# A change to a kernel

A Trainium2 kernel in Tile. Each change is traced through the code before it is run; then its result is given, and at the end why.

## The inputs

From the reference program:

~~~python
kernel_name = 'mk_prb_d1_jaxref_r8_d2275f'
_drawn_inputs = setup_inputs
def setup_inputs(seed: int=0):
    np.random.seed(seed)
    _w = jnp.asarray
    def _L0_attn_setup():
        import jax, jax.numpy as jnp
        import numpy as np
        B, S, E, H = (2, 256, 128, 8)
        DH = E // H
        F = DH // 2
        key = jax.random.key(seed)
        ks = jax.random.split(key, 7)
        sc = E ** (-0.5)
        return {'x': jax.random.normal(ks[0], (B, S, E), dtype=jnp.float32), 'Wq': jax.random.normal(ks[1], (E, E), dtype=jnp.float32) * sc, 'Wk': jax.random.normal(ks[2], (E, E), dtype=jnp.float32) * sc, 'Wv': jax.random.normal(ks[3], (E, E), dtype=jnp.float32) * sc, 'norm_w': jnp.ones((H, DH), dtype=jnp.float32), 'Wo': jax.random.normal(ks[4], (E, E), dtype=jnp.float32) * sc, 'bo': jnp.zeros((E,), dtype=jnp.float32), 'diff_weight': jnp.float32(0.2)}
    _L0_attn_in = _L0_attn_setup()
    def _L0_ffn_setup():
        import jax, jax.numpy as jnp
        import numpy as np
        D_MODEL, FF_DIM = (128, 256)
        N_SHARED, N_ROUTED, TOP_K = (1, 8, 2)
        BATCH, SEQ = (2, 256)
        key = jax.random.key(seed)
        ks = jax.random.split(key, 8)
        init = lambda k, shape: jax.random.normal(k, shape, jnp.float32) * 0.02
        x = jax.random.normal(ks[0], (BATCH, SEQ, D_MODEL), jnp.float32)
        Wg = init(ks[1], (D_MODEL, N_ROUTED))
        Ws1 = init(ks[2], (D_MODEL, FF_DIM))
        Ws3 = init(ks[3], (D_MODEL, FF_DIM))
        Ws2 = init(ks[4], (FF_DIM, D_MODEL))
        We1 = init(ks[5], (N_ROUTED, D_MODEL, FF_DIM))
        We3 = init(ks[6], (N_ROUTED, D_MODEL, FF_DIM))
        We2 = init(ks[7], (N_ROUTED, FF_DIM, D_MODEL))
        return {'x': x, 'Wg': Wg, 'Ws1': Ws1, 'Ws3': Ws3, 'Ws2': Ws2, 'We1': We1, 'We3': We3, 'We2': We2}
    _L0_ffn_in = _L0_ffn_setup()
    _d = {'L0_attn_x': _L0_attn_in['x'], 'L0_attn_Wq': _L0_attn_in['Wq'], 'L0_attn_Wk': _L0_attn_in['Wk'], 'L0_attn_Wv': _L0_attn_in['Wv'], 'L0_attn_norm_w': _L0_attn_in['norm_w'], 'L0_attn_Wo': _L0_attn_in['Wo'], 'L0_attn_bo': _L0_attn_in['bo'], 'L0_attn_diff_weight': _L0_attn_in['diff_weight'], 'L0_ffn_Wg': _L0_ffn_in['Wg'], 'L0_ffn_Ws1': _L0_ffn_in['Ws1'], 'L0_ffn_Ws3': _L0_ffn_in['Ws3'], 'L0_ffn_Ws2': _L0_ffn_in['Ws2'], 'L0_ffn_We1': _L0_ffn_in['We1'], 'L0_ffn_We3': _L0_ffn_in['We3'], 'L0_ffn_We2': _L0_ffn_in['We2']}
    _x0 = _d['L0_attn_x']
    _d['L0_attn_x'] = jax.random.normal(jax.random.fold_in(jax.random.key(seed), 1), (8, 512, 128), dtype=_x0.dtype)
    del _x0
    return _d
def setup_inputs(seed=0):
    import zlib
    import numpy as np
    out = dict(_drawn_inputs(seed))
    spreads = {'L0_attn_norm_w': (1.0, 0.2), 'L0_attn_bo': (0.0, 0.1)}
    factors = {'L0_ffn_Wg': 8.0,
     'L0_ffn_Ws1': 8.0,
     'L0_ffn_Ws3': 8.0,
     'L0_ffn_Ws2': 8.0,
     'L0_ffn_We1': 8.0,
     'L0_ffn_We3': 8.0,
     'L0_ffn_We2': 8.0}
    for name, (base, spread) in spreads.items():
        noise = np.random.default_rng([zlib.crc32(name.encode()), seed]).standard_normal(out[name].shape)
        drawn = base * np.exp(spread * noise) if base else spread * noise
        out[name] = jnp.asarray(drawn.astype(out[name].dtype))
    for name, factor in factors.items():
        out[name] = (out[name] * factor).astype(out[name].dtype)
    return out
~~~

## The kernel

This version passes the check below. Parts that the changes do not touch are left out, as marked.

~~~python
from contextlib import ExitStack
import concourse.bass as bass
import concourse.tile as tile
from concourse import mybir
from concourse.ap import dram_disjoint_views
from concourse.masks import make_identity, make_upper_triangular
from concourse._compat import with_exitstack
F32 = mybir.dt.float32
F32R = mybir.dt.float32r
I32 = mybir.dt.int32
AF = mybir.ActivationFunctionType
ALU = mybir.AluOpType
AX = mybir.AxisListType
PSUM = bass.MemoryType.PSUM
P = 128
H, DH, F = 8, 16, 8
LN_EPS = 1e-05
RMS_EPS = 1.1920928955078125e-07
TOP_K, N_SHARED = 2, 1
HH = 2 * H
STACK = 4 * F
SHIFT = STACK
WHOLE = 64
# ... lines 24 to 43 left out
):
    nc = tc.nc
    B, S, E = x.shape
    NT = S // P
    NE, _, FF = We1.shape
    NF = FF // P
    OUT_SCALE = 0.5 / (N_SHARED + TOP_K)
    TILES = B * NT
    BLOCKS = TOP_K * TILES + NE
    QUAD = 4
    QUADS = BLOCKS // QUAD
    assert BLOCKS % QUAD == 0
    const = ctx.enter_context(tc.tile_pool(name="const", bufs=1))
    p1 = ctx.enter_context(tc.tile_pool(name="p1", bufs=1))
    p2 = ctx.enter_context(tc.tile_pool(name="p2", bufs=2))
    p3 = ctx.enter_context(tc.tile_pool(name="p3", bufs=3))
    p4 = ctx.enter_context(tc.tile_pool(name="p4", bufs=4))
    p8 = ctx.enter_context(tc.tile_pool(name="p8", bufs=8))
    p9 = ctx.enter_context(tc.tile_pool(name="p9", bufs=9))
    ps_1 = ctx.enter_context(tc.tile_pool(name="ps_1", bufs=1, space=PSUM))
    ps_3 = ctx.enter_context(tc.tile_pool(name="ps_3", bufs=3, space=PSUM))
    dram = ctx.enter_context(tc.tile_pool(name="dram", bufs=1, space=bass.MemoryType.DRAM))
    def small_psum(name):
        return ps_3.tile([P, S], F32, tag="mm", name=name)
    def load_x(b, name, queue=nc.sync):
        xt = p9.tile([P, NT, E], F32, tag="x", name=f"{name}_{b}")
        queue.dma_start(out=xt, in_=x[b].rearrange("(p t) e -> p t e", t=NT))
        return xt
    xn = {0: load_x(0, "xn")}
    w_raw = const.tile([P, 4, E], F32, name="w_raw")
# ... lines 74 to 77 left out
    ident = const.tile([P, P], F32, name="ident")
    make_identity(nc, ident)
    minus_half = const.tile([P, NT], F32, name="minus_half")
    nc.gpsimd.memset(minus_half, -0.5)
    zeros = const.tile([P, E], F32, name="zeros")
    nc.gpsimd.memset(zeros, 0.0)
    ones = const.tile([P, TILES * NE], F32, name="ones")
    wg = const.tile([P, NE], F32, name="wg")
    nc.sync.dma_start(out=wg, in_=Wg)
    LONG = H * S
    noughts = dram.tile([2, LONG], F32, name="noughts")
    dw = const.tile([P, 1], F32, name="dw")
    nw = const.tile([P, 1], F32, name="nw")
    bo_b = const.tile([P, E], F32, name="bo_b")
    s1 = const.tile([P, FF], F32, name="s1")
    s3 = const.tile([P, FF], F32, name="s3")
    s2 = const.tile([P, NF, E], F32, name="s2")
    def later_loads():
        nc.sync.dma_start(
            out=noughts.rearrange("a (p e) -> (a p) e", e=2 * LONG // P), in_=zeros[:, : 2 * LONG // P]
        )
        nc.sync.dma_start(out=dw, in_=diff_weight.partition_broadcast(P))
        nc.sync.dma_start(out=nw, in_=norm_w.rearrange("h (e o) -> (h e) o", o=1))
        nc.sync.dma_start(out=bo_b, in_=bo.partition_broadcast(P))
        nc.sync.dma_start(out=s1, in_=Ws1)
        nc.sync.dma_start(out=s3, in_=Ws3)
        nc.sync.dma_start(out=s2, in_=Ws2.rearrange("(c p) d -> p c d", p=P))
        nc.sync.dma_start(out=results[TOP_K * T + BLOCKS * P :, :], in_=zeros[0:1, :])
    WIDE = 2 * FF + NF * E
    experts = dram.tile([NE * P, WIDE], F32, name="experts")
    T = B * S
    tokens = dram.tile([T, E], F32, name="tokens")
    results = dram.tile([TOP_K * T + BLOCKS * P + 1, E], F32, name="results")
    rev = const.tile([P, NE], F32, name="rev")
# ... lines 112 to 114 left out
    for i in range(2):
        vals.append(const.tile([P, NT, H, 32], F32, name=f"vals{i}"))
        qst.append(const.tile([P, H, S], F32R, name=f"qst{i}"))
        kst.append(const.tile([P, H, S], F32R, name=f"kst{i}"))
    nc.vector.memset(kst[0].bitcast(F32), 1.0)
    nc.gpsimd.memset(qst[0].bitcast(F32), 0.0)
    def later_constants():
        nc.gpsimd.memset(ones, 1.0)
        for e in range(NE):
            nc.gpsimd.memset(rev[:, e : e + 1], float(NE - e))
        for v in vals:
            nc.gpsimd.memset(v, 1.0)
    state = {b: {} for b in range(B)}
    gate = const.tile([P, TILES, NE], F32, name="gate")
    def norm(b):
        xt = xn[b]
        stats = p2.tile([P, NT, 6], F32, tag="stats", name=f"stats_{b}")
        both = p2.tile([P, NT, 2], F32, tag="both", name=f"both_{b}")
# ... lines 133 to 136 left out
        rstd = p2.tile([P, NT], F32, tag="rstd", name=f"rstd_{b}")
# ... lines 138 to 145 left out
    def keep_tokens(b):
        nc.sync.dma_start(
            out=tokens[b * S : (b + 1) * S, :].rearrange("(p t) e -> p t e", t=NT), in_=xn[b]
        )
    def turn(b):
        px = small_psum(f"px_{b}")
        for t in range(NT):
            nc.tensor.transpose(px[:, t * P : (t + 1) * P], xn[b][:, t, :], ident)
        xnT = p3.tile([P, S], F32, tag="xnT", name=f"xnT_{b}")
        return xnT, px
    pg = ps_1.tile([P, TILES * NE], F32, tag="av", name="pg")
    def gates(b, xnT):
        for t in range(NT):
            i = b * NT + t
            nc.tensor.matmul(
                pg[:, i * NE : (i + 1) * NE], xnT[:, t * P : (t + 1) * P], wg, start=True, stop=True
            )
    share = const.tile([P, TOP_K, TILES], F32, name="share")
    weights_at = const.tile([P, BLOCKS], mybir.dt.uint32, name="weights_at")
    tokens_at = const.tile([P, BLOCKS], mybir.dt.uint32, name="tokens_at")
    results_at = const.tile([P, BLOCKS], mybir.dt.uint32, name="results_at")
    slot_share = const.tile([P, BLOCKS], F32, name="slot_share")
    def route():
        numbers, row, own, spare = (counted[n] for n in ("numbers", "row", "own", "spare"))
        wide = [P, TILES, NE]
        def temp(name, shape=wide):
            return const.tile(shape, F32, name=name)
        place = const.tile([P, TOP_K, TILES], I32, name="place")
        yield 0, 0
        yield "late"
        nc.vector.tensor_scalar(gate, gate, 1.0, None, ALU.add)
        nc.vector.reciprocal(gate, gate)
        rest, at = temp("rest"), temp("at")
        picked = temp("picked", [P, TOP_K, TILES, NE])
        first = temp("first", [P, TILES])
        left = gate
        for k in range(TOP_K):
            top = share[:, k, :]
            nc.vector.tensor_reduce(top, left, AX.X, ALU.max)
            nc.vector.tensor_tensor(at, left, top.unsqueeze(2).to_broadcast(wide), ALU.is_equal)
            nc.vector.tensor_tensor(at, at, rev.unsqueeze(1).to_broadcast(wide), ALU.mult)
            nc.vector.tensor_reduce(first, at, AX.X, ALU.max)
            nc.vector.tensor_tensor(
                picked[:, k], at, first.unsqueeze(2).to_broadcast(wide), ALU.is_equal
            )
            if k == 0:
                nc.vector.scalar_tensor_tensor(rest, picked[:, 0], -2.0, gate, ALU.mult, ALU.add)
                left = rest
                yield 0, 0
                yield "late"
        nc.vector.tensor_tensor(at, picked[:, 0], picked[:, 1], ALU.add)
        yield 0.9, 1
        flat = at.rearrange("p t e -> p (t e)")
        pc = small_psum("pc")
        n = TILES * NE
        nc.tensor.matmul(pc[:, :n], before, flat, start=True, stop=True)
        nc.tensor.matmul(pc[:, n : 2 * n], ones[:, :P], flat, start=True, stop=True)
        yield "soon"
        total = temp("total", [P, TILES])
        nc.vector.tensor_tensor(total, share[:, 0, :], share[:, 1, :], ALU.add)
        nc.vector.reciprocal(total, total)
        for k in range(TOP_K):
            nc.vector.scalar_tensor_tensor(
                share[:, k, :], share[:, k, :], OUT_SCALE, total, ALU.mult, ALU.mult
            )
        yield "late"
        counts = temp("counts", [P, NE, TILES])
        nc.vector.tensor_copy(
            counts, pc[:, n : 2 * n].rearrange("p (t e) -> p e t", e=NE)
        )
        ends = p2.tile([P, NE, TILES], F32, tag="h", name="ends")
        nc.vector.tensor_tensor_scan(
# ... lines 218 to 220 left out
            0.0,
            ALU.mult,
            ALU.add,
        )
        nc.vector.tensor_tensor(counts, ends, counts, ALU.subtract)
        begin = temp("begin", [P, NE])
        nc.vector.tensor_copy(begin, counts[:, :, 0])
        count = temp("count", [P, NE])
        nc.vector.tensor_tensor(count, ends[:, :, TILES - 1], begin, ALU.subtract)
        steps = temp("steps", [P, TILES])
        nc.vector.tensor_scalar(steps, numbers[:, :TILES], float(P), None, ALU.mult)
        full = rest.rearrange("p t e -> p (t e)").rearrange("p (e t) -> p e t", e=NE)
        nc.vector.tensor_tensor(
            full,
            count.unsqueeze(2).to_broadcast([P, NE, TILES]),
            steps.unsqueeze(1).to_broadcast([P, NE, TILES]),
            ALU.is_gt,
        )
        used = temp("used", [P, NE])
        nc.vector.tensor_reduce(used, full, AX.X, ALU.add)
        behind = temp("behind", [P, NE])
        nc.vector.tensor_tensor_scan(behind, ones[:, :NE], used, 0.0, ALU.mult, ALU.add)
        yield 0, 0
        yield "late"
        past = p2.tile([P, BLOCKS, NE - 1], F32, tag="th", name="past")
        nc.vector.tensor_tensor(
            past,
            numbers[:, :BLOCKS].unsqueeze(2).to_broadcast([P, BLOCKS, NE - 1]),
            behind[:, : NE - 1].unsqueeze(1).to_broadcast([P, BLOCKS, NE - 1]),
            ALU.is_ge,
        )
        owner = temp("owner", [P, BLOCKS])
        nc.vector.tensor_reduce(owner, past, AX.X, ALU.add)
        nc.vector.tensor_scalar(owner, owner, float(P), row, ALU.mult, ALU.add)
        nc.vector.tensor_copy(weights_at, owner)
        nc.vector.tensor_tensor(behind, behind, used, ALU.subtract)
        nc.vector.scalar_tensor_tensor(behind, behind, float(P), begin, ALU.mult, ALU.subtract)
        nc.vector.tensor_tensor(
            counts, counts, behind.unsqueeze(2).to_broadcast([P, NE, TILES]), ALU.add
        )
        nc.vector.tensor_tensor(
            at,
            counts.rearrange("p e t -> p t e"),
            pc[:, :n].rearrange("p (t e) -> p t e", e=NE),
            ALU.add,
        )
        yield 0, 0
        yield "late"
        for k in range(TOP_K):
            nc.vector.tensor_tensor(picked[:, k], picked[:, k], at, ALU.mult)
            nc.vector.tensor_reduce(first, picked[:, k], AX.X, ALU.add)
            nc.vector.tensor_copy(place[:, k, :], first)
        part = const.tile([P, TOP_K, TILES], I32, name="part")
        nc.vector.tensor_scalar(part, place, 7, None, ALU.logical_shift_right)
        block = temp("block", [P, TOP_K, TILES])
        nc.vector.tensor_copy(block, part)
        nc.vector.tensor_scalar(part, place, P - 1, None, ALU.bitwise_and)
        inner = temp("inner", [P, TOP_K, TILES])
        nc.vector.tensor_copy(inner, part)
        pi = small_psum("pi")
        GROUP = 4
        groups = [(k, g) for k in range(TOP_K) for g in range(0, TILES, GROUP)]
        size = [P, GROUP, BLOCKS]
        begun = 0
        def count_in(here, what):
            nonlocal begun
            for t in range(GROUP):
                nc.tensor.matmul(
                    pi[:, : 2 * BLOCKS],
                    here[:, t, :],
                    what[:, t].rearrange("p i j -> p (i j)"),
                    start=(begun == 0),
                    stop=(begun == TOP_K * TILES - 1),
                )
                begun += 1
        def ones_of(k, g):
            gs = slice(g, g + GROUP)
            here = p2.tile([P, GROUP, P], F32, tag="th", name=f"here_{k}_{g}")
            nc.vector.tensor_tensor(
                here,
                numbers[:, :P].unsqueeze(1).to_broadcast([P, GROUP, P]),
                inner[:, k, gs].unsqueeze(2).to_broadcast([P, GROUP, P]),
                ALU.is_equal,
            )
            what = p2.tile([P, GROUP, 2, BLOCKS], F32, tag="h", name=f"what_{k}_{g}")
            nc.vector.tensor_tensor(
                what[:, :, 1],
                numbers[:, :BLOCKS].unsqueeze(1).to_broadcast(size),
                block[:, k, gs].unsqueeze(2).to_broadcast(size),
                ALU.is_equal,
            )
            for i, v in enumerate((own, share)):
                nc.vector.tensor_tensor(
                    what[:, :, i],
                    what[:, :, 1],
                    v[:, k, gs].unsqueeze(2).to_broadcast(size),
                    ALU.mult,
                )
            return here, what
        def ones_aside(k, g):
            here, what = (p8.tile([P, WIDE], F32, tag="w", name=f"{n}_{k}_{g}") for n in ("here", "what"))
            here = here[:, : GROUP * P].rearrange("p (t s) -> p t s", s=P)
            what = what[:, : GROUP * 2 * BLOCKS].rearrange("p (t i j) -> p t i j", i=2, j=BLOCKS)
            for t in range(GROUP):
                at_t = slice(g + t, g + t + 1)
                nc.gpsimd.tensor_scalar(
                    here[:, t, :], numbers, inner[:, k, at_t], None, ALU.is_equal
                )
                for i, v in enumerate((own, share)):
                    nc.gpsimd.tensor_scalar(
                        what[:, t, i],
                        numbers[:, :BLOCKS],
                        block[:, k, at_t],
                        v[:, k, at_t],
                        ALU.is_equal,
                        ALU.mult,
                    )
            return here, what
        ready = []
        aside = []
        pairs = [groups[i : i + 5] for i in range(0, len(groups), 5)]
        for some in pairs:
            aside.append(ones_aside(*some[0]))
            for group in some[1:]:
                ready.append(ones_of(*group))
                yield 0.5, 0
                count_in(*ready.pop(0))
                yield "late"
            yield 0.5, 0
            count_in(*aside.pop(0))
            yield "late"
        nc.vector.tensor_copy(slot_share, pi[:, BLOCKS : 2 * BLOCKS])
        mine = temp("mine", [P, BLOCKS])
        nc.vector.tensor_copy(mine, pi[:, :BLOCKS])
        other = temp("other", [P, BLOCKS])
        nc.vector.tensor_scalar(other, mine, float(T), float(-T), ALU.is_gt, ALU.mult)
        nc.vector.scalar_tensor_tensor(other, mine, -1.0, other, ALU.add, ALU.add)
        nc.vector.tensor_scalar(tokens_at, other, 0.0, None, ALU.max)
        nc.vector.tensor_scalar(other, mine, 0.5, None, ALU.is_lt)
        nc.vector.tensor_tensor(other, other, spare, ALU.mult)
        nc.vector.scalar_tensor_tensor(results_at, mine, -1.0, other, ALU.add, ALU.add)
    blocks, done = {}, {}
    results_of = []
    stored = set()
    combined = []
    def prepare_dram():
        nc.gpsimd.dma_start(out=experts[:, 0:FF], in_=We1.rearrange("e p f -> (e p) f"))
        nc.gpsimd.dma_start(out=experts[:, FF : 2 * FF], in_=We3.rearrange("e p f -> (e p) f"))
        wide = experts.rearrange("(e p) f -> e p f", p=P)
        for c in range(NF):
            nc.gpsimd.dma_start(
                out=wide[:, :, 2 * FF + c * E : 2 * FF + (c + 1) * E],
                in_=We2[:, c * P : (c + 1) * P, :],
            )
    def fetch(q):
        xq = p2.tile([P, QUAD, E], F32, tag="xq", name=f"xq_{q}")
        ws = []
        blocks[q] = xq, ws
        for n in range(QUAD):
            yield 0, 0
            yield "late"
            w = p8.tile([P, WIDE], F32, tag="w", name=f"w_{q}_{n}")
            j = q * QUAD + n
            nc.gpsimd.indirect_dma_start(
                out=xq[:, n, :],
                out_offset=None,
                in_=tokens[:, :],
                in_offset=bass.IndirectOffsetOnAxis(ap=tokens_at[:, j : j + 1], axis=0),
            )
            nc.gpsimd.indirect_dma_start(
                out=w,
                out_offset=None,
                in_=experts[:, :],
                in_offset=bass.IndirectOffsetOnAxis(ap=weights_at[:, j : j + 1], axis=0),
            )
            ws.append(w)
    def swiglu(products, tag, name):
        yield 1.75, 2
        ph, pl = products()
        yield "soon"
        th = p2.tile([P, S], F32, tag="th", name=f"th_{name}")
        nc.scalar.activation(th, ph, AF.Tanh, scale=0.5)
        nc.vector.scalar_tensor_tensor(th, th, 1.0, ph, ALU.add, ALU.mult)
        yield "late"
        h = p2.tile([P, S], F32, tag=tag, name=f"h_{name}")
        nc.vector.tensor_tensor(h, th, pl, ALU.mult)
        return h
    def expert(q):
        yield 0.45, 1
        xq, ws = blocks.pop(q)
        px = small_psum(f"pxq_{q}")
        for n in range(QUAD):
            nc.tensor.transpose(px[:, n * P : (n + 1) * P], xq[:, n, :], ident)
        yield "late"
        xT = p2.tile([P, S], F32, tag="xT", name=f"xT_{q}")
        nc.scalar.copy(xT, px)
        hs = []
        for c in range(NF):
            def products():
                pair = []
                for i in range(2):
                    ph = small_psum(f"ph_{q}_{c}_{i}")
                    for n in range(QUAD):
                        ns = slice(n * P, (n + 1) * P)
                        f = i * FF + c * P
                        nc.tensor.matmul(
                            ph[:, ns], ws[n][:, f : f + P], xT[:, ns], start=True, stop=True
                        )
                    pair.append(ph)
                return pair
            hs.append((yield from swiglu(products, "h", f"{q}_{c}")))
        yield 1.8, 1
        py = small_psum(f"py_{q}")
        for n in range(QUAD):
            ns = slice(n * P, (n + 1) * P)
            for c in range(NF):
                f = 2 * FF + c * E
                nc.tensor.matmul(
                    py[:, ns], hs[c][:, ns], ws[n][:, f : f + E], start=(c == 0), stop=(c == NF - 1)
                )
        yield "late"
        y = p2.tile([P, QUAD, E], F32, tag="y", name=f"y_{q}")
        for n in range(QUAD):
            j = q * QUAD + n
            nc.scalar.activation(
                y[:, n, :],
                py[:, n * P : (n + 1) * P],
                AF.Identity,
                scale=slot_share[:, j : j + 1],
            )
        done[q] = y
    def store(q):
        if not results_of:
            results_of.extend(dram_disjoint_views(results[:, :], BLOCKS))
        for n in range(QUAD):
            yield 0, 0
            yield "late"
            y = done[q]
            if n == QUAD - 1:
                stored.add(q)
            j = q * QUAD + n
            nc.gpsimd.indirect_dma_start(
                out=results_of[j],
                out_offset=bass.IndirectOffsetOnAxis(ap=results_at[:, j : j + 1], axis=0),
                in_=y[:, n, :],
                in_offset=None,
            )
    def settle(b):
        st = state[b]
        st["sums"] = st.get("sums", 0) + 1
        if st["sums"] == 2:
            nc.sync.dma_start(out=out[b].rearrange("(p t) e -> p t e", t=NT), in_=st["r"])
            del state[b]
    def residual(b):
        st = state[b]
        r = st["r"] = load_x(b, "r")
        yield 0, 0
        yield "late"
        nc.gpsimd.tensor_tensor(r, r, bo_b.unsqueeze(1).to_broadcast([P, NT, E]), ALU.add)
    def combine(b):
        ys = []
        yield 0, 0
        yield "soon"
        r = state[b]["r"]
        for k in range(TOP_K):
            at = k * T + b * S
            y = p2.tile([P, NT, E], F32, tag="xq" if k else "y", name=f"ym_{b}_{k}")
            nc.sync.dma_start(
                out=y, in_=results[at : at + S, :].rearrange("(p t) e -> p t e", t=NT)
            )
            ys.append(y)
        combined.append(b)
        yield "late"
        for y in ys:
            nc.vector.tensor_tensor(r, r, y, ALU.add)
        settle(b)
    def prepare(b):
        st = state[b]
        yield 0.45, 1
        xnT, px = turn(b)
        st["xnT"] = xnT
        yield "late"
        nc.scalar.copy(xnT, px)
        yield 1.75, 2
        pqs = [small_psum(f"pq_{b}_{i}") for i in range(2)]
        for i in range(2):
            nc.tensor.matmul(
                pqs[i], w_c[:, i].rearrange("p i f u -> p (i f u)"), xnT, start=True, stop=True
            )
        parts = []
        for i in range(2):
            yield ("soon", "late")[i]
            upper = p1.tile([P, S], F32R, tag=f"upper{i}", name=f"upper_{b}_{i}")
            nc.scalar.copy(upper, pqs[i])
            lower = p1.tile([P, S], F32R, tag=f"lower{i}", name=f"lower_{b}_{i}")
            nc.vector.tensor_tensor(lower, pqs[i], upper.bitcast(F32), ALU.subtract)
            parts.append((upper, lower))
        q, k = qst[b % 2], kst[b % 2]
        if b > 1:
            for half in range(2):
                nc.sync.dma_start(
                    out=q[64 * half + SHIFT : 64 * half + SHIFT + 2]
                    .bitcast(F32)
                    .rearrange("p u s -> p (u s)"),
                    in_=noughts,
                )
        for part, i in ((0, 0), (0, 1), (1, 0), (1, 1)):
            dst = (q, k)[i]
            for s in range(2):
                row_of = (2 * part + s, part + 2 * s)[i]
                for half in range(2):
                    queue = nc.scalar if b == 0 and (part, i) == (0, 1) else nc.sync
                    queue.dma_start(
                        out=dst[64 * half + row_of : 64 * half + STACK : 4].bitcast(F32),
                        in_=parts[i][part][64 * half : 64 * half + 64, :].bitcast(F32),
                    )
        yield 0.9, 1
        pv = small_psum(f"pv_{b}")
        for t in range(NT):
            nc.tensor.matmul(
                pv[:, t * P : (t + 1) * P],
                xnT[:, t * P : (t + 1) * P],
                w_t[:, 0, :],
                start=True,
                stop=True,
            )
        yield "late"
        nc.scalar.copy(
            vals[b % 2].rearrange("p t h e -> p (t h) e")[:, :, 0:DH],
            pv.rearrange("p (n e) -> p n e", e=DH),
        )
    ROWS = [slice(WHOLE * i, WHOLE * (i + 1)) for i in range(2)]
    def maxima(b, w):
        q, k = qst[b % 2], kst[b % 2]
        most = p2.tile([P, NT, 2, 2], F32, tag="most", name=f"most_{b}_{w}")
        for u in range(2):
            for t in range(NT):
                free = (b, w) == (0, 0) or (b, w, u) == (0, 1, 0)
                tag = "sc" if free and t % 2 else "mx"
                sc = ps_1.tile([P, 2, S], F32, tag=tag, name=f"mx_{b}_{w}_{u}_{t}")
# ... lines 561 to 570 left out
        parts = p2.tile([P, 2, 2, 2, NT], F32, tag="parts", name=f"parts_{b}_{w}")
# ... lines 572 to 577 left out
    def shift(b, w):
# ... lines 579 to 584 left out
        rows = p2.tile([n, P], F32, tag="rows", name=f"rows_{b}_{w}")
# ... lines 586 to 591 left out
    def scores(b, w, c, u):
        sc = ps_1.tile([P, 2, S], F32, tag="sc", name=f"sc_{b}_{w}_{c}_{u}")
        for i in range(2):
            nc.tensor.matmul(
                sc[:, i, :],
                kst[b % 2][ROWS[i], 2 * w + u, c * P : (c + 1) * P],
                qst[b % 2][ROWS[i], 2 * w + u, :],
                start=True,
                stop=True,
            )
        pe = p4.tile([P, 2, S], F32, tag="pe", name=f"pe_{b}_{w}_{c}_{u}")
        nc.scalar.activation(pe, sc, AF.Exp, scale=F**-0.5)
        return pe
    def weigh(b, w, c, pes):
        st = state[b]
        if c == 0:
            st["av"] = ps_1.tile([P, S], F32, tag="av", name=f"av_{b}_{w}")
# ... lines 609 to 618 left out
        if c == NT - 1:
            ov = st["ov", w] = p2.tile([P, S], F32, tag="ov", name=f"ov_{b}_{w}")
# ... lines 621 to 625 left out
            def products():
                pair = []
                for i, w in enumerate((s1, s3)):
                    ph = small_psum(f"ps_{b}_{c}_{i}")
                    nc.tensor.matmul(
                        ph, w[:, c * P : (c + 1) * P], st["xnT"], start=True, stop=True
                    )
                    pair.append(ph)
                return pair
            hs.append((yield from swiglu(products, "hs", f"s_{b}_{c}")))
        st["h"] = hs
    def fold(b, w):
        st = state[b]
        yield 0.45, 1
        if w == 0:
            st["o"] = p2.tile([P, NT, H, DH], F32, tag="o", name=f"o_{b}")
# ... lines 642 to 648 left out
        rec = p2.tile([P, n], F32, tag="rec", name=f"rec_{b}_{w}")
        nc.vector.reciprocal(rec, pn[:, :, DH])
        on = p2.tile([P, n, DH], F32, tag="on", name=f"on_{b}_{w}")
# ... lines 652 to 654 left out
        half = on.rearrange("p (t u i) e -> p t u i e", u=2, i=2)
# ... lines 656 to 659 left out
    def conclude(b):
        st = state[b]
        yield 0, 0
        yield "late"
        o = st["o"].rearrange("p t h e -> p t (h e)")
        sq = p1.tile([P, NT, E], F32, tag="sq", name=f"sq_{b}")
        rms = p2.tile([P, NT], F32, tag="rms", name=f"rms_{b}")
        for t in range(NT):
            nc.scalar.activation(sq[:, t, :], o[:, t, :], AF.Square, accum_out=rms[:, t : t + 1])
        nc.vector.tensor_scalar(rms, rms, 1.0 / E, RMS_EPS, ALU.mult, ALU.add)
        nc.gpsimd.tensor_tensor(rms, rms, minus_half, ALU.pow)
        yield 0, 0
        yield "late"
        for t in range(NT):
            nc.scalar.activation(o[:, t, :], o[:, t, :], AF.Identity, scale=rms[:, t : t + 1])
        yield 0.45, 1
        pn = small_psum(f"pn_{b}")
        for t in range(NT):
            nc.tensor.transpose(pn[:, t * P : (t + 1) * P], o[:, t, :], ident)
        yield "late"
        oT = p1.tile([P, S], F32, tag="oT", name=f"oT_{b}")
        nc.scalar.activation(oT, pn, AF.Identity, scale=nw_s)
        yield 1.35, 1
        pz = small_psum(f"pz_{b}")
        h0, h1 = st["h"]
        for t in range(NT):
            if t == NT // 2:
                yield "soon"
                yield 1.35, 0
            ts = slice(t * P, (t + 1) * P)
            for i, (left, right) in enumerate(((h0, s2[:, 0, :]), (h1, s2[:, 1, :]), (oT, w_t[:, 1, :]))):
                nc.tensor.matmul(pz[:, ts], left[:, ts], right, start=(i == 0), stop=(i == 2))
        yield "late"
        r = st["r"]
        nc.vector.tensor_tensor(r, pz.rearrange("p (t e) -> p t e", e=E), r, ALU.add)
        settle(b)
    STEPS = 4 * NT
    AHEAD = 12
    MIX = 26
    EACH = 4.9
    ROOM = 2.25
    BANKS = 3
    jobs = []
    class Job:
        def __init__(self, first, last, pieces, part, ready):
            self.first, self.last, self.left, self.part, self.ready = first, last, pieces, part, ready
            self.next = None
            self.must = False
        def go(self):
            self.next = next(self.part, None)
            if not isinstance(self.next, str):
                self.left -= 1
    def job(first, last, pieces, part, ready=None):
        jobs.append(Job(first, last, pieces, part, ready or (lambda: True)))
    job(0, 23, 22, route())
    for b in range(B):
        at = STEPS * b
        st = state[b]
        if b == 1:
            job(0, 6, 3, prepare(b))
        elif b > 1:
            job(at - 16, at - 10, 3, prepare(b))
        job(at + 6, at + 17, 2, shared(b))
        job(at + 3, at + 4, 1, residual(b))
        for w in range(4):
            job(at + 4 * w + 5, at + 4 * w + 6, 1, fold(b, w), lambda st=st, w=w: ("ov", w) in st)
            if b or w:
                job(at + 4 * w - 2, at + 4 * w - 2, 1, shift(b, w))
                jobs[-1].must = True
        job(at + 18, at + 24, 5, conclude(b), lambda st=st: st.get("folds") == 4 and "h" in st)
    for q in range(QUADS):
        at = int(MIX + EACH * q)
        job(at - 4, at - 1, QUAD, fetch(q))
        job(at, at + 6, 4, expert(q), lambda q=q: len(blocks.get(q, ((), ()))[1]) == QUAD)
        job(at + 5, at + 8, QUAD, store(q), lambda q=q: q in done)
    for b in range(B):
        at = int(MIX + EACH * QUADS + 5)
        job(at, at + b + 1, 1, combine(b), lambda b=b: stored == set(range(QUADS)) and len(combined) + 1 >= b)
    def run(part):
        for _ in part:
            pass
    before = const.tile([P, P], F32, name="before")
    counted = {}
    def count_up():
        make_upper_triangular(nc, before, diag=False)
        for name, shape, pattern, base, step in (
            ("numbers", [P, P], [[1, P]], 0, 0),
            ("row", [P, 1], [[1, 1]], 0, 1),
            ("own", [P, TOP_K, TILES], [[T, TOP_K], [S, B], [1, NT]], 1, NT),
            ("spare", [P, BLOCKS], [[P, BLOCKS]], TOP_K * T + 1, 1),
        ):
            whole = const.tile(shape, I32, name=f"{name}_i")
            nc.gpsimd.iota(whole, pattern, base=base, channel_multiplier=step)
            t = counted[name] = const.tile(shape, F32, name=name)
            nc.gpsimd.tensor_copy(t, whole)
    tiles = iter([(b, w, n) for b in range(B) for w in range(4) for n in range(8)])
    streams = {}
    def next_maxima(n):
        for _ in range(n):
            found = next(tiles, None)
            if found is None:
                return
            b, w, k = found
            if k == 0:
                streams[b, w] = maxima(b, w)
            next(streams[b, w])
            if k == 7:
                run(streams.pop((b, w)))
    with tc.manual_schedule():
# ... lines 769 to 773 left out
        w_c = const.tile([P, 2, 2, F, H], F32, name="w_c")
# ... lines 775 to 779 left out
        w_t = const.tile([P, 2, E], F32, name="w_t")
# ... lines 781 to 814 left out
        sides = const.tile([P, 1], F32, name="sides")
# ... lines 816 to 818 left out
        keep = const.tile([P, 1], F32, name="keep")
        nc.vector.tensor_scalar(keep, dw, -1.0, 1.0, ALU.mult, ALU.add)
        nw_s = const.tile([P, 1], F32, name="nw_s")
# ... lines 822 to 827 left out
        next_maxima(AHEAD - 8)
        def pieces(step):
            room, banks = ROOM if step < total else 99.0, BANKS - (step < 24)
            begun = []
            for j in sorted(jobs, key=lambda j: (not j.must, j.last - j.left, j.first)):
                if step < j.first or (j.next is None and not j.ready()):
                    continue
                j.next = j.next or next(j.part)
                cost, need = j.next
                late = step > j.last - j.left
                if need > banks or (cost > room + 0.5 * late and cost > 0 and not (late and begun == [])):
                    continue
                j.go()
                room -= cost
                banks -= need
                begun.append(j)
            return begun
        def follow(begun, when):
            for j in begun:
                if j.next == when:
                    j.go()
                    if j.next is None:
                        jobs.remove(j)
        total = STEPS * B
        pes = last = None
        step = 0
        while step < total + 1 or jobs:
            for second_half in range(2):
                if step < total:
                    b, r = divmod(step, STEPS)
                    w, c = divmod(r, NT)
                    pe = scores(b, w, c, second_half)
                    pes = [pe] if not second_half else pes + [pe]
                next_maxima(1)
                if not second_half:
                    begun = pieces(step)
                    follow(begun, "soon")
                else:
                    follow(begun, "late")
                    if last is not None:
                        weigh(*last)
                    last = (b, w, c, pes) if step < total else None
            step += 1
_INS = [
    "L0_attn_x",
# ... lines 873 to 887 left out
_OUTS = [((8, 512, 128), "float32")]
def kernel(**inputs):
# ... lines 890 to 896 left out
    for name in _INS:
        a = _np.ascontiguousarray(inputs[name])
        arrays[f"in_{name}_dram"] = a
        args.append(
            nc.dram_tensor(
# ... lines 902 to 904 left out
    for i, (shape, dtype) in enumerate(_OUTS):
        dt = _mybir.dt.from_np(_np.dtype(dtype))
        args.append(nc.dram_tensor(f"out_{i}_dram", shape, dt, kind="ExternalOutput").ap())
# ... lines 908 to 913 left out
~~~

## The check

Each version is built for the chip and then run in the instruction-level simulator with its race detector on. The run must end, and the outputs must be finite and agree with the reference within bounds. A version can fail by a data race, a semaphore race, a deadlock, NaN or inf, wrong values, a read of memory that it has not written, or a refusal by the build. The simulator fills memory that was never written with NaN and refuses most reads of bytes that still belong to an earlier tile. Tile gives a tile its slot at its first write; tiles of one tag take their slots in the order in which the code first writes them, while other ready work may be reordered; a deadlock over slots is found when the kernel is built. The race detector takes semaphore waits and drains, with what follows from them, as order. Queue order serves between TensorE's matmuls and transposes, except in the row-tile case below; on another engine it does not order a compute instruction's write after an earlier compute instruction's read, whatever the distance. It also counts as data races, when nothing orders them, two engines on one PSUM bank and 32-partition quadrant, reads included; two matmuls from different row tiles of one tiling mode into one bank and quadrant; and two Pool instructions in which different Q7 cores both read or both write the same 16 partitions, the cores being counted from each operand's start partition. A wait on an engine's compute instruction covers its earlier compute instructions. Most reads of SBUF or PSUM bytes last written under another tensor's name are refused, padding included.

## Change 1, to the kernel above

~~~diff
--- before.py
+++ after.py
@@ -1,3 +1,4 @@
+from collections import deque
 from contextlib import ExitStack
 import concourse.bass as bass
 import concourse.tile as tile
@@ -161,28 +162,38 @@
                 pg[:, i * NE : (i + 1) * NE], xnT[:, t * P : (t + 1) * P], wg, start=True, stop=True
             )
     share = const.tile([P, TOP_K, TILES], F32, name="share")
-    weights_at = const.tile([P, BLOCKS], mybir.dt.uint32, name="weights_at")
+    expert_of = const.tile([P, BLOCKS], I32, name="expert_of")
     tokens_at = const.tile([P, BLOCKS], mybir.dt.uint32, name="tokens_at")
     results_at = const.tile([P, BLOCKS], mybir.dt.uint32, name="results_at")
-    slot_share = const.tile([P, BLOCKS], F32, name="slot_share")
     def route():
-        numbers, row, own, spare = (counted[n] for n in ("numbers", "row", "own", "spare"))
+        numbers, own, spare = (counted[n] for n in ("numbers", "own", "spare"))
         wide = [P, TILES, NE]
         def temp(name, shape=wide):
             return const.tile(shape, F32, name=name)
         place = const.tile([P, TOP_K, TILES], I32, name="place")
-        yield 0, 0
-        yield "late"
+        pauses = 0
+        def pause():
+            nonlocal pauses
+            if pauses % 2 == 0:
+                yield 0, 0
+            yield ("soon", "late")[pauses % 2]
+            pauses += 1
+        yield from pause()
         nc.vector.tensor_scalar(gate, gate, 1.0, None, ALU.add)
-        nc.vector.reciprocal(gate, gate)
+        for half in range(2):
+            yield from pause()
+            some = gate[:, half * TILES // 2 : (half + 1) * TILES // 2, :]
+            nc.vector.reciprocal(some, some)
         rest, at = temp("rest"), temp("at")
         picked = temp("picked", [P, TOP_K, TILES, NE])
         first = temp("first", [P, TILES])
         left = gate
         for k in range(TOP_K):
+            yield from pause()
             top = share[:, k, :]
             nc.vector.tensor_reduce(top, left, AX.X, ALU.max)
             nc.vector.tensor_tensor(at, left, top.unsqueeze(2).to_broadcast(wide), ALU.is_equal)
+            yield from pause()
             nc.vector.tensor_tensor(at, at, rev.unsqueeze(1).to_broadcast(wide), ALU.mult)
             nc.vector.tensor_reduce(first, at, AX.X, ALU.max)
             nc.vector.tensor_tensor(
@@ -191,8 +202,6 @@
             if k == 0:
                 nc.vector.scalar_tensor_tensor(rest, picked[:, 0], -2.0, gate, ALU.mult, ALU.add)
                 left = rest
-                yield 0, 0
-                yield "late"
         nc.vector.tensor_tensor(at, picked[:, 0], picked[:, 1], ALU.add)
         yield 0.9, 1
         flat = at.rearrange("p t e -> p (t e)")
@@ -209,6 +218,7 @@
                 share[:, k, :], share[:, k, :], OUT_SCALE, total, ALU.mult, ALU.mult
             )
         yield "late"
+        pauses = 0
         counts = temp("counts", [P, NE, TILES])
         nc.vector.tensor_copy(
             counts, pc[:, n : 2 * n].rearrange("p (t e) -> p e t", e=NE)
@@ -222,11 +232,13 @@
             ALU.mult,
             ALU.add,
         )
+        yield from pause()
         nc.vector.tensor_tensor(counts, ends, counts, ALU.subtract)
         begin = temp("begin", [P, NE])
         nc.vector.tensor_copy(begin, counts[:, :, 0])
         count = temp("count", [P, NE])
         nc.vector.tensor_tensor(count, ends[:, :, TILES - 1], begin, ALU.subtract)
+        yield from pause()
         steps = temp("steps", [P, TILES])
         nc.vector.tensor_scalar(steps, numbers[:, :TILES], float(P), None, ALU.mult)
         full = rest.rearrange("p t e -> p (t e)").rearrange("p (e t) -> p e t", e=NE)
@@ -241,7 +253,7 @@
         behind = temp("behind", [P, NE])
         nc.vector.tensor_tensor_scan(behind, ones[:, :NE], used, 0.0, ALU.mult, ALU.add)
         yield 0, 0
-        yield "late"
+        yield "soon"
         past = p2.tile([P, BLOCKS, NE - 1], F32, tag="th", name="past")
         nc.vector.tensor_tensor(
             past,
@@ -251,8 +263,8 @@
         )
         owner = temp("owner", [P, BLOCKS])
         nc.vector.tensor_reduce(owner, past, AX.X, ALU.add)
-        nc.vector.tensor_scalar(owner, owner, float(P), row, ALU.mult, ALU.add)
-        nc.vector.tensor_copy(weights_at, owner)
+        nc.vector.tensor_copy(expert_of, owner)
+        yield "late"
         nc.vector.tensor_tensor(behind, behind, used, ALU.subtract)
         nc.vector.scalar_tensor_tensor(behind, behind, float(P), begin, ALU.mult, ALU.subtract)
         nc.vector.tensor_tensor(
@@ -264,12 +276,13 @@
             pc[:, :n].rearrange("p (t e) -> p t e", e=NE),
             ALU.add,
         )
-        yield 0, 0
-        yield "late"
+        pauses = 0
         for k in range(TOP_K):
+            yield from pause()
             nc.vector.tensor_tensor(picked[:, k], picked[:, k], at, ALU.mult)
             nc.vector.tensor_reduce(first, picked[:, k], AX.X, ALU.add)
             nc.vector.tensor_copy(place[:, k, :], first)
+        yield from pause()
         part = const.tile([P, TOP_K, TILES], I32, name="part")
         nc.vector.tensor_scalar(part, place, 7, None, ALU.logical_shift_right)
         block = temp("block", [P, TOP_K, TILES])
@@ -286,9 +299,9 @@
             nonlocal begun
             for t in range(GROUP):
                 nc.tensor.matmul(
-                    pi[:, : 2 * BLOCKS],
+                    pi[:, :BLOCKS],
                     here[:, t, :],
-                    what[:, t].rearrange("p i j -> p (i j)"),
+                    what[:, t, :],
                     start=(begun == 0),
                     stop=(begun == TOP_K * TILES - 1),
                 )
@@ -302,54 +315,51 @@
                 inner[:, k, gs].unsqueeze(2).to_broadcast([P, GROUP, P]),
                 ALU.is_equal,
             )
-            what = p2.tile([P, GROUP, 2, BLOCKS], F32, tag="h", name=f"what_{k}_{g}")
-            nc.vector.tensor_tensor(
-                what[:, :, 1],
-                numbers[:, :BLOCKS].unsqueeze(1).to_broadcast(size),
-                block[:, k, gs].unsqueeze(2).to_broadcast(size),
-                ALU.is_equal,
-            )
-            for i, v in enumerate((own, share)):
+            yield
+            what = p2.tile([P, GROUP, BLOCKS], F32, tag="h", name=f"what_{k}_{g}")
+            for i, v in enumerate((block, own)):
                 nc.vector.tensor_tensor(
-                    what[:, :, i],
-                    what[:, :, 1],
+                    what,
+                    what if i else numbers[:, :BLOCKS].unsqueeze(1).to_broadcast(size),
                     v[:, k, gs].unsqueeze(2).to_broadcast(size),
-                    ALU.mult,
+                    (ALU.is_equal, ALU.mult)[i],
                 )
-            return here, what
+            yield here, what
         def ones_aside(k, g):
             here, what = (p8.tile([P, WIDE], F32, tag="w", name=f"{n}_{k}_{g}") for n in ("here", "what"))
             here = here[:, : GROUP * P].rearrange("p (t s) -> p t s", s=P)
-            what = what[:, : GROUP * 2 * BLOCKS].rearrange("p (t i j) -> p t i j", i=2, j=BLOCKS)
+            what = what[:, : GROUP * BLOCKS].rearrange("p (t j) -> p t j", j=BLOCKS)
             for t in range(GROUP):
                 at_t = slice(g + t, g + t + 1)
                 nc.gpsimd.tensor_scalar(
                     here[:, t, :], numbers, inner[:, k, at_t], None, ALU.is_equal
                 )
-                for i, v in enumerate((own, share)):
-                    nc.gpsimd.tensor_scalar(
-                        what[:, t, i],
-                        numbers[:, :BLOCKS],
-                        block[:, k, at_t],
-                        v[:, k, at_t],
-                        ALU.is_equal,
-                        ALU.mult,
-                    )
+                nc.gpsimd.tensor_scalar(
+                    what[:, t, :],
+                    numbers[:, :BLOCKS],
+                    block[:, k, at_t],
+                    own[:, k, at_t],
+                    ALU.is_equal,
+                    ALU.mult,
+                )
             return here, what
-        ready = []
-        aside = []
-        pairs = [groups[i : i + 5] for i in range(0, len(groups), 5)]
-        for some in pairs:
-            aside.append(ones_aside(*some[0]))
-            for group in some[1:]:
-                ready.append(ones_of(*group))
-                yield 0.5, 0
-                count_in(*ready.pop(0))
-                yield "late"
-            yield 0.5, 0
+        aside = [ones_aside(*group) for group in groups[1::2][:2]]
+        ahead = iter(groups[1::2][2:])
+        for group in groups[::2]:
+            yield 0, 0
+            yield "soon"
+            made = ones_of(*group)
+            next(made)
+            yield "late"
+            here, what = next(made)
+            yield 1.2, 0
+            count_in(here, what)
             count_in(*aside.pop(0))
-            yield "late"
-        nc.vector.tensor_copy(slot_share, pi[:, BLOCKS : 2 * BLOCKS])
+            yield "soon"
+            later = next(ahead, None)
+            if later:
+                aside.append(ones_aside(*later))
+        yield "late"
         mine = temp("mine", [P, BLOCKS])
         nc.vector.tensor_copy(mine, pi[:, :BLOCKS])
         other = temp("other", [P, BLOCKS])
@@ -359,7 +369,8 @@
         nc.vector.tensor_scalar(other, mine, 0.5, None, ALU.is_lt)
         nc.vector.tensor_tensor(other, other, spare, ALU.mult)
         nc.vector.scalar_tensor_tensor(results_at, mine, -1.0, other, ALU.add, ALU.add)
-    blocks, done = {}, {}
+    blocks, done = {}, set()
+    errands = deque()
     results_of = []
     stored = set()
     combined = []
@@ -376,10 +387,7 @@
         xq = p2.tile([P, QUAD, E], F32, tag="xq", name=f"xq_{q}")
         ws = []
         blocks[q] = xq, ws
-        for n in range(QUAD):
-            yield 0, 0
-            yield "late"
-            w = p8.tile([P, WIDE], F32, tag="w", name=f"w_{q}_{n}")
+        def gather(n, w):
             j = q * QUAD + n
             nc.gpsimd.indirect_dma_start(
                 out=xq[:, n, :],
@@ -387,13 +395,21 @@
                 in_=tokens[:, :],
                 in_offset=bass.IndirectOffsetOnAxis(ap=tokens_at[:, j : j + 1], axis=0),
             )
-            nc.gpsimd.indirect_dma_start(
-                out=w,
-                out_offset=None,
-                in_=experts[:, :],
-                in_offset=bass.IndirectOffsetOnAxis(ap=weights_at[:, j : j + 1], axis=0),
-            )
             ws.append(w)
+        for n in range(QUAD):
+            yield 0, 0
+            yield "late"
+            w = p8.tile([P, WIDE], F32, tag="w", name=f"w_{q}_{n}")
+            j = q * QUAD + n
+            e = nc.values_load(
+                expert_of[0:1, j : j + 1],
+                engines=[mybir.EngineType.SP],
+                min_val=0,
+                max_val=NE - 1,
+                skip_runtime_bounds_check_because="a count of NE - 1 comparisons",
+            )
+            nc.sync.dma_start(out=w, in_=experts[bass.ds(e * P, P), :])
+            errands.append(lambda n=n, w=w: gather(n, w))
     def swiglu(products, tag, name):
         yield 1.75, 2
         ph, pl = products()
@@ -440,24 +456,10 @@
                 )
         yield "late"
         y = p2.tile([P, QUAD, E], F32, tag="y", name=f"y_{q}")
-        for n in range(QUAD):
-            j = q * QUAD + n
-            nc.scalar.activation(
-                y[:, n, :],
-                py[:, n * P : (n + 1) * P],
-                AF.Identity,
-                scale=slot_share[:, j : j + 1],
-            )
-        done[q] = y
-    def store(q):
+        nc.scalar.copy(y.rearrange("p n e -> p (n e)"), py)
         if not results_of:
             results_of.extend(dram_disjoint_views(results[:, :], BLOCKS))
-        for n in range(QUAD):
-            yield 0, 0
-            yield "late"
-            y = done[q]
-            if n == QUAD - 1:
-                stored.add(q)
+        def scatter(n):
             j = q * QUAD + n
             nc.gpsimd.indirect_dma_start(
                 out=results_of[j],
@@ -465,6 +467,11 @@
                 in_=y[:, n, :],
                 in_offset=None,
             )
+            if n == QUAD - 1:
+                stored.add(q)
+        for n in range(QUAD):
+            errands.append(lambda n=n: scatter(n))
+        done.add(q)
     def settle(b):
         st = state[b]
         st["sums"] = st.get("sums", 0) + 1
@@ -491,8 +498,12 @@
             ys.append(y)
         combined.append(b)
         yield "late"
-        for y in ys:
-            nc.vector.tensor_tensor(r, r, y, ALU.add)
+        for k, y in enumerate(ys):
+            for t in range(NT):
+                i = b * NT + t
+                nc.vector.scalar_tensor_tensor(
+                    r[:, t, :], y[:, t, :], share[:, k, i : i + 1], r[:, t, :], ALU.mult, ALU.add
+                )
         settle(b)
     def prepare(b):
         st = state[b]
@@ -711,7 +722,7 @@
                 self.left -= 1
     def job(first, last, pieces, part, ready=None):
         jobs.append(Job(first, last, pieces, part, ready or (lambda: True)))
-    job(0, 23, 22, route())
+    job(0, 22, 27, route())
     for b in range(B):
         at = STEPS * b
         st = state[b]
@@ -729,9 +740,8 @@
         job(at + 18, at + 24, 5, conclude(b), lambda st=st: st.get("folds") == 4 and "h" in st)
     for q in range(QUADS):
         at = int(MIX + EACH * q)
-        job(at - 4, at - 1, QUAD, fetch(q))
+        job(at - 5, at - 2, QUAD, fetch(q), lambda q=q: q < 2 or q - 2 in done)
         job(at, at + 6, 4, expert(q), lambda q=q: len(blocks.get(q, ((), ()))[1]) == QUAD)
-        job(at + 5, at + 8, QUAD, store(q), lambda q=q: q in done)
     for b in range(B):
         at = int(MIX + EACH * QUADS + 5)
         job(at, at + b + 1, 1, combine(b), lambda b=b: stored == set(range(QUADS)) and len(combined) + 1 >= b)
@@ -744,7 +754,6 @@
         make_upper_triangular(nc, before, diag=False)
         for name, shape, pattern, base, step in (
             ("numbers", [P, P], [[1, P]], 0, 0),
-            ("row", [P, 1], [[1, 1]], 0, 1),
             ("own", [P, TOP_K, TILES], [[T, TOP_K], [S, B], [1, NT]], 1, NT),
             ("spare", [P, BLOCKS], [[P, BLOCKS]], TOP_K * T + 1, 1),
         ):
@@ -851,7 +860,7 @@
         total = STEPS * B
         pes = last = None
         step = 0
-        while step < total + 1 or jobs:
+        while step < total + 1 or jobs or errands:
             for second_half in range(2):
                 if step < total:
                     b, r = divmod(step, STEPS)
@@ -859,6 +868,8 @@
                     pe = scores(b, w, c, second_half)
                     pes = [pe] if not second_half else pes + [pe]
                 next_maxima(1)
+                if errands:
+                    errands.popleft()()
                 if not second_half:
                     begun = pieces(step)
                     follow(begun, "soon")
~~~

### Trace

1. Hunks, in order.
- `deque` import.
- `weights_at` (uint32) becomes `expert_of` (I32, [128, BLOCKS]); `slot_share` goes.
- `route` loses `row` and gets `pause()`; `gate` is inverted in two halves; several yields move.
- `owner` is copied unscaled into `expert_of`.
- `count_in` fills `pi[:, :BLOCKS]` only; `what` is [P, 4, BLOCKS] in tag "h"; `ones_of` becomes a generator; every second group is built on Pool in tag "w".
- `fetch` loads a register on SP, issues one plain DMA for `w`, and queues `gather` as an errand.
- `expert` copies `py` unscaled and queues the scatters; `store` goes; `done` is a set.
- `combine` multiplies by `share`.
- The job windows of `route` and `fetch` move; `row` goes from `count_up`.
- The main loop pops one errand per half step.

2. Constants: x is (8, 512, 128), so NT = 4, TILES = 32, NE = 8, BLOCKS = 72, QUADS = 18, T = 4096, WIDE = 768. `groups` has 2 × 8 = 16 entries.

3. Does the yield protocol survive `pause()`? `pieces` unpacks `cost, need = j.next`, so a string left over from an earlier step would raise an error. Even calls yield (0, 0) then "soon"; odd calls yield "late". The opening run is tuple, soon | late | tuple, soon | late | tuple, soon | late | tuple, soon, and then `yield 0.9, 1`. After "late", `pauses = 0` resets: tuple, soon | late, then (0, 0), soon, late, and the second reset. The place loop gives tuple, soon | late, then tuple, soon. Each group gives (0, 0), soon, late, (1.2, 0), soon, and the generator closes with "late". No two "soon" fall in one step and no string crosses a step. The protocol holds.

4. Is the arithmetic still right? Unscaled rows go to `results`, and `combine` multiplies `y[:, t, :]` by `share[:, k, i : i + 1]` with i = b·NT + t. `own` is 1 + k·T + 512·b + t + 4p, so row k·T + 512·b + 4p + t holds token (p, t). That is what "(p t) e -> p t e" reads back. `share` was scaled by `OUT_SCALE` over the total before. An empty slot has `mine` = 0, takes token 0 and lands in a spare row from 8192 upward, which `combine` never reads. The sums agree with the earlier form.

5. `expert_of`: `past` makes 7 comparisons, so the owner is 0 to 7 in every partition. `experts[bass.ds(e * P, P), :]` is then inside 1024 rows, and partition p gets row 128e + p, as the old `owner * P + row` gave. The copy to I32 precedes the load only if that part of `route` has run, which step 8 checks.

6. New operands: the scalars `inner[:, k, at_t]`, `block[:, k, at_t]` and `own[:, k, at_t]` are [P, 1] in F32 on Pool, all in SBUF. `what` is rewritten in place with the same pattern for input and output. `nc.scalar.copy` reads one PSUM bank of 512 fp32 and writes SBUF, which the Trainium skill's PSUM page allows ScalarE. Tag "h" shrinks from 576 to 512 floats. Nothing illegal appears here.

7. Tag "w" has 8 slots. Two aside pairs take 4 tiles and each later pair takes 2 more after a `count_in` has consumed an older pair. The builds are in the order in which they are consumed, so the slots turn over. `fetch(q)` for q ≥ 2 waits for `q - 2 in done`, whose matmuls are already issued by then. No cycle shows.

8. When does `route` finish, now that `fetch` starts at step 21? `pieces` calls `j.go()` once per job per step, and `follow` only runs past "soon" and "late". One tuple is therefore consumed per step. The tuples of `route`:
- opening pauses: 4 (before the add; before the second reciprocal; before the middle of k = 0; before the middle of k = 1);
- `yield 0.9, 1`: the 5th;
- after the scan: the 6th;
- before `past`: the 7th;
- before place k = 0: the 8th;
- before `part`: the 9th;
- `for group in groups[::2]`: 8 trips with two tuples each, `yield 0, 0` and `yield 1.2, 0`: 16.

The total is 25. `job(0, 22, 27, route())` starts it at step 0, so tuple n is consumed no earlier than step n − 1. First trips: the add is at step 0, and `expert_of` (7th) is written at step 6. Middle: the first group takes steps 9 and 10. Last: the eighth group takes steps 23 and 24, and the closing "late" falls in the second half of step 24.

The argument 27 against 25 tuples only alters sorting and `late`; it cannot put two tuples into one step. The passing form has 5 + 16 = 21 tuples, so it can end at step 20, before its `fetch(0)` at step 22.

9. When is `tokens_at` first read? For q = 0, `at = int(26 + 0)` = 26 and `job(at - 5, at - 2, QUAD, fetch(q), ...)` gives first = 21; `q < 2` makes it ready. Its tuple is (0, 0). The cost test needs `cost > 0` and the need of 0 passes, so nothing can hold it back. At step 21:
- `pieces` runs it to "late";
- `follow(begun, "late")` allocates `w_0_0`, loads `expert_of` (written at step 6) and appends `gather(0, w)` to `errands`.

`errands` was empty, because only `fetch` and `expert` append to it. At step 22, first half, before `pieces(step)`, `errands.popleft()()` runs that gather. Its offsets are `tokens_at[:, 0:1]`.

10. Is there an earlier write of `tokens_at`? The only printed one is `nc.vector.tensor_scalar(tokens_at, other, 0.0, None, ALU.max)`, after the closing "late" of `route`, at step 24 at the earliest. The gather of n = 0 is traced at step 22 and that of n = 1 at step 23. The n = 2 gather at step 24 is popped in the first half, still before that "late". Three gathers are thus written ahead of the write.

Could Tile still order the write first? Dependencies come from access history in the order of the code. A read written first is followed by the write as a write after a read, so it never waits for it. Moreover the matmuls into `pi` that fill `mine` are not complete by step 22. The tile has no first write, hence no valid contents, when the gather asks for its offsets.

Lines 822 to 827 and other parts are left out. No printed line advances `route` outside the main loop, and the passing counts fit a start at step 0.

11. Later places, briefly. Scatter errands read `results_at`, written at step 24; the first `expert` needs four gathers, so its scatters come after that write. `stored.add(q)` runs after the fourth scatter has been issued, so `combine` stays behind the scatters in the code. `while ... or errands` drains the queue.

12. Weighing. One fault stands: `gather` for blocks 0 to 2 takes its row numbers from `tokens_at` at steps 22 to 24, while `route` needs 25 steps and writes them at the end of step 24. It does not depend on timing between engines, since the order of the code itself is wrong. The expected outcome is a refused read of memory that was never written, met at the first gather, ahead of any wrong value further on. The remaining doubt is the unprinted setup, should it advance `route` by about three pieces.

Verdict before the run: it reads memory that it has not written, or goes out of bounds (chance of passing: 12 in 100).

### Result

The version read memory that it had not written, or went out of bounds.

~~~text
RuntimeError: Attempt to read data for sbuf tensor tokens_at_140 (id: 36) accessed memory that's uninitialized
~~~

## Trying a fix

Steps 8 to 10 found it: `tokens_at_140` is `tokens_at`, asked for its offsets by the first gather at step 22, ahead of its write at step 24. A repair must hold `fetch` until `route` has written both index tables; a flag does so whatever step `route` ends on.

~~~diff
--- before.py
+++ after.py
@@ -370,6 +370,8 @@
         nc.vector.tensor_tensor(other, other, spare, ALU.mult)
         nc.vector.scalar_tensor_tensor(results_at, mine, -1.0, other, ALU.add, ALU.add)
+        routed.append(True)
     blocks, done = {}, set()
     errands = deque()
+    routed = []
     results_of = []
     stored = set()
@@ -741,5 +743,5 @@
     for q in range(QUADS):
         at = int(MIX + EACH * q)
-        job(at - 5, at - 2, QUAD, fetch(q), lambda q=q: q < 2 or q - 2 in done)
+        job(at - 5, at - 2, QUAD, fetch(q), lambda q=q: routed and (q < 2 or q - 2 in done))
         job(at, at + 6, 4, expert(q), lambda q=q: len(blocks.get(q, ((), ()))[1]) == QUAD)
     for b in range(B):
~~~

No `fetch` can start before `tokens_at`, `results_at` and `expert_of` are written, so its first step is 25. Blocks 0 and 1 then load side by side: 8 tiles in the 8 slots of tag "w", two errands queued and two popped per step. Scatters of q - 2 precede gathers of q, so "y" and "xq" turn over. The risk is a fault in the register-addressed load of `experts` or in the shifted later steps, which the error hid. Chance of passing: 80 in 100.

The patched version passed the check.

The pass confirms that holding `fetch` behind `route` cures the fault; the patched version was not run on a chip. "So its first step is 25" gives the earliest step, since `route` may end later. Given up is the start at step 21: the loads of `w` wait too, though of what `route` writes they need only `expert_of`. "A repair must hold `fetch`" is thus too strict: gating the gathers alone would also put the write of `tokens_at` before its reads and would keep that overlap, but no run tested it.

## Why change 1 failed

Tile orders conflicting accesses as the code writes them, so it does not make a read traced before a tile's first write wait for it. In the passing kernel `route` had 21 tuples and could end at step 20, with `fetch(0)` from step 22: only that timetable protected the offsets. A chip (not run) would be harmed: the code has the gather use whatever offsets lie there.

The trace in hindsight. Steps 8 to 10 decided it, and the recount of 25 tuples and three early gathers agrees with them.

Step 6, on which the verdict does not rest, is wrong to list as new three Pool scalars (`inner`, `block`, `own`) that the passing kernel's `ones_aside` already used. The result settles the stated doubt about the unprinted setup: it did not advance `route` enough. It also shows that building ended, so step 7's "No cycle shows" held there, and the patched version's pass bears it out for the later start too. The message does not name the instruction or the block.

To carry over. When a change adds pieces to a job in a step-driven schedule or starts its consumer earlier, count the producer's yields against the consumer's first step, unless the readiness test itself asks whether the producer has finished.
